# A change to a kernel

A Trainium2 kernel in raw Bass. Each change is traced through the code before it is run; then its result is given, and at the end why.

## The inputs

The reference program's inputs, by name, type and shape:

~~~text
x: float32 [16, 64, 256]
ctx_2048: float32 [16, 64, 256]
mask_BxS2_bk0: bool [16, 64]
g_xattn: float32 [2]
g_ffn: float32 [2]
L0_xattn_w: float32 [256]
L0_xattn_u: float32 [256]
L0_ffn_w_gate_up: float32 [2048, 256]
L0_ffn_w_proj: float32 [256, 1024]
L1_ffn_weight: float32 [256, 256]
L1_ffn_weight_scale: float32 []
L1_ffn_bias: float32 [256]
~~~

## The kernel

This version passes the check below. Parts that the changes do not touch are left out, as marked.

~~~python
from contextlib import ExitStack
import concourse.bass as bass
from concourse import mybir
from concourse.alu_op_type import AluOpType as ALU
ACT = mybir.ActivationFunctionType
AX_X = mybir.AxisListType.X
F32 = mybir.dt.float32
BF16 = mybir.dt.bfloat16
FP16 = mybir.dt.float16
U16 = mybir.dt.uint16
U32 = mybir.dt.uint32
U8 = mybir.dt.uint8
P = 128
LN_EPS = 1e-5
RMS_EPS = 2.0 ** -23
GROUP = 64
SCALE_MIN = 1e-8
WARM_UP = 10
WARM_LAST = 6
WARM_TURN = 8
BONUS_CAP = 60.0
FP8_MAX = 448.0
# ... lines 23 to 25 left out
MASKED = 1e30
def gated_blocks(nc, x, ctx_in, mask, g_xattn, g_ffn, w_decay, u_bonus, w_gate_up, w_proj,
                 w_lin, w_lin_scale, b_lin, out):
    B, T, C = x.shape
    H = w_proj.shape[1]
    NTOK = B * T
    TILES = NTOK // P
    CHUNKS = 2
    TPC = TILES // CHUNKS
    CT = TPC * P
    BPC = B // CHUNKS
    CH = C // P
    HT = H // P
    RG = 4
    PAIRS = 6
    UNITS = 2 * TILES
    PARTS = [(0, 2), (2, 2), (4, 2), (6, 1), (7, 1)]
    LOW_DVE = 8
    TANH_FROM = 11
    SPACE = [6, 7, 4, 5, 0]
    LAST = [(0, 2), (2, 2), (4, 2), (6, 1), (7, 1)]
    LAST_BANK = [1, 2, 3, 6, 5]
    X_PARTS = [(0, 2), (2, 2), (4, 2), (6, 2)]
    XN_BANKS = [(2, 3), (6, 7)]
    GU_PAIRS = 4
    QUANT_ORDER = [0, 1, 4, 2, 3, 5]
    REST_BANK = [6, 4, 6, 4, 6, 6]
    SCALE_ROWS = 24
    SCALE_ROW = [0, 8, 4, 12, 16, 20]
    BLOCKS = SCALE_ROWS // 2
    WARM_FRONT = 6
    WARM_ROWS = 16
    GUARD_ROWS = 65
    X_PIECES = [(0, 2), (2, 4), (4, 8)]
    WQ_GATE, WQ_UP, WQ_PROJ = [1, 4], [2, 5], [3, 6]
    assert (C, T, H, CT) == (256, 64, 1024, 512)
    with ExitStack() as ctx:
        def sb(name, shape, dt=F32):
            return ctx.enter_context(nc.sbuf_tensor(name, shape, dt))
        def sem(name):
            return ctx.enter_context(nc.semaphore(name))
        ps = ctx.enter_context(nc.psum_tensor("ps", [P, 8, 512], F32))
        xs = sb("xs", [P, TILES, C])
# ... lines 69 to 75 left out
        wabs = sb("wabs", [P, PAIRS, 1024], BF16)
        wscale = sb("wscale", [P, PAIRS, 1024], BF16)
        wmask = sb("wmask", [P, 2, 1024], BF16)
        wsign = sb("wsign", [P, 2, 1024], BF16)
        ident = sb("ident", [P, P])
        sign_bits = sb("sign_bits", [P, 1], U32)
        group_sum = sb("group_sum", [P, BLOCKS, SCALE_ROWS], BF16)
        group_spread = sb("group_spread", [SCALE_ROWS, BLOCKS, P], BF16)
        neg_bf = sb("neg_bf", [P, P], BF16)
        scales = sb("scales", [SCALE_ROWS, 512], BF16)
        scale_max = sb("scale_max", [16, 1])
        wu_row = sb("wu_row", [2, C])
        gate_row = sb("gate_row", [1, 5])
        dec_ones = sb("dec_ones", [P, BPC * (T + 1)])
        minus_half = sb("minus_half", [P, TPC])
        t_row = sb("t_row", [GUARD_ROWS, CT], BF16)
        ngrow = sb("ngrow", [1, C])
        ngres = sb("ngres", [1, C])
        ngres2 = sb("ngres2", [1, C], BF16)
# ... lines 95 to 100 left out
        tg = sb("tg", [P, 4])
# ... lines 102 to 106 left out
        stats = sb("stats", [P, TILES, 6])
        mv = sb("mv", [P, 4, TILES, 2])
# ... lines 109 to 138 left out
        E = sb("E", [P, TILES, P])
# ... lines 140 to 157 left out
        ET = wp_raw[:, 0, :]
# ... lines 159 to 163 left out
        res = xs
        in_x = [sem("in_x0"), sem("in_x1"), sem("in_x2")]
# ... lines 166 to 176 left out
        rest_ready = sem("rest_ready")
# ... lines 178 to 182 left out
        ident_ready = sem("ident_ready")
        const_ready = sem("const_ready")
        group_0 = sem("group_0")
        spread_0 = sem("spread_0")
        group_ready = sem("group_ready")
        edges_ready = sem("edges_ready")
        dec_0 = sem("dec_0")
        dec_ready = sem("dec_ready")
        cols_ready = sem("cols_ready")
        decay_exp = sem("decay_exp")
        tg_ready = sem("tg_ready")
        guard_rows = sem("guard_rows")
        GV_ready = sem("GV_ready")
        vT_ready = sem("vT_ready")
        kT_ready = sem("kT_ready")
        ctxT_ready = sem("ctxT_ready")
        G_ready = sem("G_ready")
        den_ready = sem("den_ready")
        ln_den = sem("ln_den")
        inv_ready = sem("inv_ready")
        scan_ready = sem("scan_ready")
# ... lines 204 to 208 left out
        y_ready = sem("y_ready")
        yT_ready = sem("yT_ready")
        res_ready = [sem(f"res_ready{i}") for i in range(4)]
        mv_ready = [sem(f"mv_ready{i}") for i in range(4)]
        ve_ready = sem("ve_ready")
        rstd_ready = [sem(f"rstd_ready{i}") for i in range(4)]
        xn_ready = [sem(f"xn_ready{i}") for i in range(4)]
        xn_ready_act = sem("xn_ready_act")
        own_v = sem("own_v")
# ... lines 218 to 263 left out
        wl_f = sem("wl_f")
# ... lines 265 to 283 left out
        ROW_GROUPS = [0, 2, 1, 3]
        def unit(n):
            if n < 2 * TPC:
                return n % TPC, n // TPC
            return n // 2, n % 2
        def proj_at(i):
            bank = (4, 4, 5, 5, 4, 4, 5, 0)[i]
            o = 0 if i >= 6 else (i % 2) * C
            return ps[:, bank, o:o + C]
        def xn_bank(k):
            return ps[:, XN_BANKS[k // 2][k % 2], :].rearrange("p (c t) -> p c t", c=CH)
        def part_tile(q, j):
            o = (j % 2) * C
            return ps[:, SPACE[q], o:o + C]
        def by_half(a):
            return a.rearrange("p (c t) -> p c t", c=CH)
        def last_tokens(k):
            first, n = LAST[k]
            return slice(first * P, (first + n) * P)
        def xqt_block(k):
            return xqt[:, :, last_tokens(k)]
        def xqa_block(k):
            return xqa[:, :, last_tokens(k)]
        def xq_block(k):
            return xq[:, :, last_tokens(k)]
# ... lines 309 to 330 left out
        def _(pool):
            own = [0]
            def link(ins):
                own[0] += 1
                ins.then_inc(own_p, 1)
                pool.wait_ge(own_p, own[0])
# ... lines 337 to 351 left out
            def power_and_shift(stage, first, n, count):
                tiles = slice(first, first + n)
                pool.wait_ge(mv_ready[stage], count)
                link(pool.tensor_scalar(ve[:, stage, tiles], mv[:, stage, tiles, 1], LN_EPS, 1.0, ALU.add, ALU.mult))
                pool.tensor_tensor(rstd[:, stage, tiles], ve[:, stage, tiles], minus_half[:, 0:n],
                                   ALU.pow).then_inc(rstd_ready[stage], 1)
                link(pool.tensor_scalar(nmean[:, tiles], mv[:, stage, tiles, 0], -1.0, 0.0, ALU.mult, ALU.add))
                pool.wait_ge(rstd_ready[stage], count)
                pool.tensor_tensor(shift[:, tiles], nmean[:, tiles], rstd[:, stage, tiles],
                                   ALU.mult).then_inc(shift_ready, 1)
            def power(stage, first, n, count):
                tiles = slice(first, first + n)
                pool.wait_ge(mv_ready[stage], count)
                link(pool.tensor_scalar(ve[:, stage, tiles], mv[:, stage, tiles, 1], LN_EPS, 1.0, ALU.add, ALU.mult))
                pool.tensor_tensor(rstd[:, stage, tiles], ve[:, stage, tiles], minus_half[:, 0:n],
                                   ALU.pow).then_inc(rstd_ready[stage], 1)
            def wkv_product(k):
                v = ctxT[:, k % CH, CT:NTOK].rearrange("p (b t) -> p b t", t=T)
                pool.wait_ge(ctxT_ready, k + 1)
                pool.wait_ge(G_ready, k + 1)
                pool.tensor_tensor(kv[:, k, 1, :, 1:T + 1], kv[:, k, 0, :, 1:T + 1], v, ALU.mult).then_inc(GV_ready, 1)
# ... lines 373 to 377 left out
            power_and_shift(1, 0, TPC, 1)
            pool.wait_ge(tg_ready, 2)
            pool.tensor_tensor(wls_tg[:, :], wls[:, :], tg[:, 3:4], ALU.mult).then_inc(wls_ready, 1)
            def weight_part(n):
                if n == 0:
                    pool.wait_ge(wl_f, 1)
                    ins = pool.tensor_scalar(wl_parts[:, 0, :, :], wl[:, :, :], 1.0, 0.0, ALU.mult, ALU.add)
                elif n == 1:
                    ins = pool.tensor_tensor(wl_res[:, 0, :, :], wl[:, :, :], wl_parts[:, 0, :, :], ALU.subtract)
                elif n == 2:
                    ins = pool.tensor_scalar(wl_parts[:, 1, :, :], wl_res[:, 0, :, :], 1.0, 0.0, ALU.mult, ALU.add)
                else:
                    ins = pool.tensor_tensor(wl_parts[:, 2, :, :], wl_res[:, 0, :, :], wl_parts[:, 1, :, :], ALU.subtract)
                ins.then_inc(wl_ready, 1)
            def mean_square(q):
                first, n = PARTS[q]
                tiles = slice(first, first + n)
                pool.wait_ge(sq_ready, 2 * (first + n) + (2 if q == 0 else 0))
                link(pool.tensor_tensor(msum[:, tiles], ssq[:, 0, tiles], ssq[:, 1, tiles], ALU.add))
                link(pool.tensor_scalar(msq[:, tiles], msum[:, tiles], 1.0 / H, rms_eps[:, 0:1], ALU.mult, ALU.add))
                link(pool.tensor_tensor(rinv[:, tiles], msq[:, tiles], minus_half[:, 0:n], ALU.pow))
                pool.tensor_scalar(rcoef[:, tiles], rinv[:, tiles], tg[:, 2:3], 0.0, ALU.mult,
                                   ALU.add).then_inc(rms_ready, 1)
# ... lines 401 to 407 left out
            pool.wait_ge(in_bias, 16)
            pool.tensor_scalar(bias_g[:, :], bias_bc[:, :], tg[:, 3:4], 0.0, ALU.mult, ALU.add).then_inc(bias_ready, 1)
            for n in range(4):
                if n > 0:
# ... lines 412 to 424 left out
        def _(act):
            act.dma_start(wu_row[0:1, :], w_decay.rearrange("(a c) -> a c", a=1)).then_inc(in_wu, 16)
            act.dma_start(wu_row[1:2, :], u_bonus.rearrange("(a c) -> a c", a=1)).then_inc(in_wu, 16)
            act.dma_start(gate_row[:, 0:2], g_xattn.rearrange("(a c) -> a c", a=1)).then_inc(in_gates, 16)
            act.dma_start(gate_row[:, 2:4], g_ffn.rearrange("(a c) -> a c", a=1)).then_inc(in_gates, 16)
            act.dma_start(gate_row[:, 4:5], w_lin_scale.rearrange("(a c) -> a c", a=1)).then_inc(in_gates, 16)
            act.preload_act_table_set("exp_and_others")
            act.wait_ge(gates_ps, 1)
            act.activation(tg[:, :], ps[:, 6, 0:4], ACT.Tanh).then_inc(tg_ready, 1)
            act.activation(wls[:, :], ps[:, 6, 4:5], ACT.Copy, scale=-1.0).then_inc(tg_ready, 1)
            act.preload_act_table_set("natural_log_exp_and_others")
            act.wait_ge(cols_ready, 2)
            act.activation(exp_out[:, :], exp_in[:, :], ACT.Exp).then_inc(decay_exp, 1)
            act.wait_ge(dec_0, 2)
            act.wait_ge(decay_exp, 1)
            for c in range(CH):
                act.activation(dec[:, c, :], dec_ones[:, :], ACT.Copy, scale=decay[:, c:c + 1]).then_inc(dec_ready, 1)
            def front_values(h):
                for c in range(CH):
                    act.wait_ge(vT_ready, CH * h + c + 1)
                    act.activation(ctxT[:, c, h * CT:(h + 1) * CT], ps[:, 2 + c, :], ACT.Copy).then_inc(ctxT_ready, 1)
            def front_keys(h):
                if h == 0:
                    act.wait_ge(edges_ready, 1)
                for c in range(CH):
                    k = CH * h + c
                    kps = ps[:, c, :].rearrange("p (b t) -> p b t", t=T)
                    act.wait_ge(kT_ready, k + 1)
                    act.activation(kv[:, k, 0, :, 1:T + 1], kps, ACT.Exp).then_inc(G_ready, 1)
            def invert(k):
                act.wait_ge(den_ready, k + 1)
                act.activation(den[:, k, :], den[:, k, :], ACT.Ln).then_inc(ln_den, 1)
                act.wait_ge(ln_den, k + 1)
                act.activation(den[:, k, :], den[:, k, :], ACT.Exp, scale=-1.0).then_inc(inv_ready, 1)
            def ln_apply(stage, first, n, count):
                act.wait_ge(shift_ready, count)
                for i in range(first, first + n):
                    ins = act.activation(xn[:, i, :], res[:, i, :], ACT.Identity, scale=rstd[:, stage, i:i + 1],
                                         bias=shift[:, i:i + 1])
                ins.then_inc(xn_ready_act, 1)
            def weights_in(p):
                act.wait_ge(wT_ps, p + 1)
                act.activation(wT[:, p, :], ps[:, 4 + 2 * (p % 2):6 + 2 * (p % 2), :].rearrange("p a b -> p (a b)"), ACT.Copy).then_inc(wT_ready, 1)
            def rest_in(n):
                p = QUANT_ORDER[n]
                bank = REST_BANK[n]
                act.wait_ge(rest_ps, n + 1)
                act.activation(wscale[:, p, :].rearrange("p (a b) -> p a b", a=2), ps[:, bank:bank + 2, :],
                               ACT.Copy).then_inc(rest_ready, 1)
            def xn_high(k):
                h, o = X_PARTS[k][0] // TPC, (X_PARTS[k][0] % TPC) * P
                act.wait_ge(xnT_ps, k + 1)
                act.activation(xhi[:, h, :, o:o + 2 * P], xn_bank(k), ACT.Copy).then_inc(xhi_ready, 1)
            def xn_low(k):
                h, o = X_PARTS[k][0] // TPC, (X_PARTS[k][0] % TPC) * P
                act.wait_ge(xleft_ps, k + 1)
                act.activation(xlo[:, h, :, o:o + 2 * P], xn_bank(k), ACT.Copy).then_inc(xlo_ready, 1)
            front_values(0)
            front_keys(0)
            weights_in(0)
            weights_in(1)
            front_values(1)
            weights_in(2)
            weights_in(3)
            invert(0)
            front_keys(1)
            weights_in(4)
            weights_in(5)
            invert(1)
            rest_in(0)
            rest_in(1)
            ln_apply(1, 0, TPC // 2, 1)
            rest_in(2)
            xn_high(0)
            xn_high(1)
            xn_low(0)
            xn_low(1)
            invert(2)
            invert(3)
            act.preload_act_table_set("silu_and_others")
            def silu(n):
                act.wait_ge(gate_ps, n + 1)
                if n >= 2:
                    act.wait_ge(h_ready, n - 1)
                if n < TANH_FROM:
                    act.activation(sil[:, n % 2, :], ps[:, 0, :], ACT.Silu).then_inc(sil_ready, 1)
                else:
                    act.activation(sil[:, n % 2, :], ps[:, 0, :], ACT.Tanh, scale=0.5).then_inc(th_ready, 1)
            def square(n):
                i, f = unit(n)
                act.wait_ge(h_ready, n + 1)
                act.activation(sq[:, n % 2, :], hbuf[:, n % 2, :], ACT.Square, accum_out=ssq[:, f, i:i + 1]).then_inc(sq_ready, 1)
            def h_high(n):
                act.wait_ge(hT_ps, n + 1)
                act.activation(hhi[:, n % 2, :], ps[:, 3, :], ACT.Copy).then_inc(hhi_ready, 1)
            def h_low(n):
                act.wait_ge(left_ps, n + 1)
                act.activation(hlo[:, n % 2, :], ps[:, 3, :], ACT.Copy).then_inc(hlo_ready, 1)
            def linear_weight():
                act.wait_ge(wlT_ps, 1)
                act.wait_ge(wls_ready, 1)
                act.activation(wl[:, :, :].rearrange("p c o -> p (c o)"), ps[:, 7, :], ACT.Copy,
                               scale=wls_tg[:, 0:1]).then_inc(wl_f, 1)
            def channels_in(out, q, ps_sem, done):
                first, n = PARTS[q]
                act.wait_ge(ps_sem, q + 1)
                act.activation(out[:, :, first * P:(first + n) * P],
                               ps[:, SPACE[q], 0:CH * n * P].rearrange("p (c t) -> p c t", c=CH), ACT.Copy).then_inc(done, 1)
            def softmax_exp(q):
                first, n = PARTS[q]
                act.wait_ge(scs_ready, q + 1)
                act.wait_ge(E_0, 1)
                for s in range(2):
                    r = slice(64 * s, 64 * s + 64)
                    act.activation(E[r, first:first + n, 64 * s:64 * s + 64], scs[r, first:first + n, :],
                                   ACT.Exp).then_inc(E_ready, 1)
            def attn_in(q):
                first, n = PARTS[q]
                act.wait_ge(ET_ps, q + 1)
                act.activation(ET[:, first * P:(first + n) * P], ps[:, SPACE[q], 0:n * P], ACT.Copy).then_inc(ET_ready, 1)
            for n in range(UNITS):
                if n == TANH_FROM:
# ... lines 547 to 599 left out
            def magnitude(k, scale):
                act.activation(xqa_block(k), xn3T[:, :, last_tokens(k)], ACT.Abs, scale=scale[:, 0:1]).then_inc(xqa_ready, 1)
            def scaled(k):
                act.activation(xqt_block(k), xn3T[:, :, last_tokens(k)], ACT.Copy, scale=finv[:, 0:1]).then_inc(xqv_ready, 1)
# ... lines 604 to 613 left out
        def _(pe):
            def front_values(h):
                pe.wait_ge(in_ctx[h], 16)
                for c in range(CH):
                    if h > 0:
                        pe.wait_ge(ctxT_ready, CH * (h - 1) + c + 1)
                    for i in range(TPC):
                        t = pe.transpose(ps[:, 2 + c, i * P:(i + 1) * P],
                                         ctx_sb[:, h * TPC + i, c * P:(c + 1) * P], ident[:, :])
                    t.then_inc(vT_ready, 1)
            def front_keys(h):
# ... lines 625 to 628 left out
                for c in range(CH):
# ... lines 630 to 634 left out
                    mm = pe.matmul(ps[:, c, :], ngparts[0:GUARD_ROWS, c * P:(c + 1) * P], t_row[0:GUARD_ROWS, :],
                                   start=False, stop=True, skip_group_check=True)
                    mm.then_inc(kT_ready, 1)
            def weight_transposes(p):
                if p < GU_PAIRS:
# ... lines 640 to 655 left out
            def weight_sums(p):
                if p == 0:
                    pe.wait_ge(wT_ready, PAIRS)
                    pe.wait_ge(group_ready, 2)
                pe.wait_ge(wabs_ready, p + 1)
                for a in range(2):
                    mm = pe.matmul(ps[0:SCALE_ROWS, 6, :], group_sum[:, SCALE_ROW[p] // 2 + a, :],
                                   wabs[:, p, a * 512:(a + 1) * 512], start=(p == 0 and a == 0),
                                   stop=(p == PAIRS - 1 and a == 1), skip_group_check=True)
                mm.then_inc(wsum_ps, 1)
            def weight_rest(n):
                p = QUANT_ORDER[n]
                if n == 0:
                    pe.wait_ge(wT_ready, PAIRS)
                    pe.wait_ge(spread_ready, 1)
                    pe.wait_ge(neg_ready, 2)
                if n >= 2:
                    pe.wait_ge(rest_ready, (0, 0, 1, 2, 3, 5)[n])
                pe.wait_ge(wsc_ready, 1)
                pe.wait_ge(wabs_ready, p + 1)
                for a in range(2):
                    bank = REST_BANK[n] + a
                    pe.matmul(ps[:, bank, :], group_spread[:, SCALE_ROW[p] // 2 + a, :], scales[:, :],
                              start=True, stop=False)
                    mm = pe.matmul(ps[:, bank, :], neg_bf[:, :], wabs[:, p, a * 512:(a + 1) * 512], start=False, stop=True)
                mm.then_inc(rest_ps, 1)
            def spread_scales():
                pe.wait_ge(scale_max_ready, 1)
                t = pe.transpose(ps[:, 1, 0:16], scale_max[:, :].broadcast_to([16, P]), ident[0:16, 0:16])
                t.then_inc(gspread_ps, 1)
            def spread_greatest():
                pe.wait_ge(xn3T_ready, 2)
                pe.wait_ge(amax_ready, 1)
                pe.transpose(ps[:, 7, 0:P], amax1[:, :].broadcast_to([P, P]), ident[:, :]).then_inc(aspread_ps, 1)
            def y_back(h):
                pe.wait_ge(y_ready, CH * (h + 1))
                if h == 0:
                    pe.wait_ge(ctxT_ready, CHUNKS * CH)
                else:
                    pe.wait_ge(rest_ready, PAIRS)
                    pe.wait_ge(wl_f, 1)
                for i in range(TPC):
                    for c in range(CH):
                        o = (i % 2) * C + c * P
                        t = pe.transpose(ps[:, XN_BANKS[h][i // 2], o:o + P], y[:, CH * h + c, i * P:(i + 1) * P], ident[:, :])
                    if i % 2:
                        t.then_inc(yT_ready, 1)
            def ffn_in(k):
                first, n = X_PARTS[k]
                bank = XN_BANKS[k // 2][k % 2]
                pe.wait_ge(res_ready[1], (1, 1, 2, 3)[k])
                if k == 0:
                    pe.wait_ge(xn_ready_act, 1)
                else:
                    pe.wait_ge(xn_ready[1], k)
                for c in range(CH):
                    for i in range(n):
                        o = (c * n + i) * P
                        t = pe.matmul(ps[:, bank, o:o + P], xn[:, first + i, c * P:(c + 1) * P], ident[:, :],
                                      start=(c == 0 and i == 0), stop=False, is_transpose=True, skip_group_check=True)
                t.then_inc(xnT_ps, 1)
            def ffn_in_left(k):
                first, n = X_PARTS[k]
                h, o = first // TPC, (first % TPC) * P
                pe.wait_ge(xhi_ready, k + 1)
                pe.matmul(xn_bank(k), neg_ident[:, :], xhi[:, h, :, o:o + n * P], start=False, stop=True,
                          skip_group_check=True).then_inc(xleft_ps, 1)
            def channel_major(stage, q, ready):
                first, n = PARTS[q]
                if stage == 2:
                    pe.wait_ge(xn_ready[2], q + 1)
                    if q < 2:
                        pe.wait_ge(xlo_ready, q + 3)
                elif q < 2:
                    pe.wait_ge(xn_ready_act, q + 2)
                else:
                    pe.wait_ge(xn_ready[3], q - 1)
                for c in range(CH):
                    for i in range(n):
                        o = (c * n + i) * P
                        t = pe.transpose(ps[:, SPACE[q], o:o + P], xn[:, first + i, c * P:(c + 1) * P], ident[:, :])
                t.then_inc(ready, 1)
            def products(n, up):
                i, f = unit(n)
                h, o = i // TPC, (i % TPC) * P
                bank = 1 + n % 2 if up else 0
                for c in range(CH):
                    w = wT[:, 2 * f + up, c * 512:(c + 1) * 512]
                    pe.matmul(ps[:, bank, :], xhi[:, h, c, o:o + P], w, start=(c == 0), stop=False)
                    mm = pe.matmul(ps[:, bank, :], xlo[:, h, c, o:o + P], w, start=False, stop=(c == CH - 1))
                return mm
            def gate(n):
                if n == 0:
                    pe.wait_ge(G_ready, CHUNKS * CH)
                    pe.wait_ge(xlo_ready, 1)
                    pe.wait_ge(wq_ready, WQ_GATE[0])
                if n == 2:
                    pe.wait_ge(xlo_ready, 2)
                if n == TPC:
                    pe.wait_ge(wq_ready, WQ_GATE[1])
                if n == 2 * TPC:
                    pe.wait_ge(xlo_ready, 3)
                if n == 3 * TPC:
                    pe.wait_ge(xlo_ready, 4)
                if n >= 1:
                    pe.wait_ge(sil_ready, n)
                products(n, 0).then_inc(gate_ps, 1)
            def up(n):
                if n == 0:
                    pe.wait_ge(wq_ready, WQ_UP[0])
                    pe.wait_ge(gmax_done, 1)
                if n == TPC:
                    pe.wait_ge(wq_ready, WQ_UP[1])
                if n >= 2:
                    pe.wait_ge(h_ready, n - 1)
                products(n, 1).then_inc(up_ps, 1)
            def h_back(n):
                pe.wait_ge(h_ready, n + 1)
                if n >= 1:
                    pe.wait_ge(hlo_ready, n)
                for j in range(4):
                    t = pe.matmul(ps[:, 3, j * P:(j + 1) * P], hbuf[:, n % 2, j * P:(j + 1) * P], ident[:, :],
                                  start=(j == 0), stop=False, is_transpose=True, skip_group_check=True)
                t.then_inc(hT_ps, 1)
            def h_left(n):
                pe.wait_ge(hhi_ready, n + 1)
                pe.matmul(ps[:, 3, :], neg_ident[:, :], hhi[:, n % 2, :], start=False, stop=True,
                          skip_group_check=True).then_inc(left_ps, 1)
            def project(n):
                i, f = unit(n)
                if n == 0:
                    pe.wait_ge(rest_ready, 4)
                    pe.wait_ge(wT_ready, PAIRS)
                    pe.wait_ge(wq_ready, WQ_PROJ[0])
                if n == TPC:
                    pe.wait_ge(wq_ready, WQ_PROJ[1])
                if n == 8:
                    pe.wait_ge(res_ready[2], 1)
                if n == 12:
                    pe.wait_ge(res_ready[2], 2)
                if n == 14:
                    pe.wait_ge(sil_ready, UNITS)
# ... lines 798 to 804 left out
                if f == 1:
                    mm.then_inc(proj_ps, 1)
            def scores(q):
                first, n = PARTS[q]
                pe.wait_ge(qT_ready, q + 1)
                for i in range(n):
                    for s in range(2):
                        r = (first + i) * P + 64 * s
                        for c in range(CH):
                            mm = pe.matmul(ps[64 * s:64 * s + 64, SPACE[q], i * T:(i + 1) * T],
                                           qT[:, c, r:r + 64], ctxT[:, c, r:r + 64],
                                           start=(c == 0), stop=(c == CH - 1))
                mm.then_inc(sc_ps, 1)
            def probs_back(q):
                first, n = PARTS[q]
                pe.wait_ge(E_ready, 2 * (q + 1))
                pe.wait_ge(sc_read, q + 1)
                for i in range(n):
                    t = pe.transpose(ps[:, SPACE[q], i * P:(i + 1) * P], E[:, first + i, :], ident[:, :])
                t.then_inc(ET_ps, 1)
            def attend(q):
                first, n = PARTS[q]
                pe.wait_ge(ET_ready, q + 1)
                for i in range(n):
                    mm = pe.matmul(part_tile(q, i), ET[:, (first + i) * P:(first + i + 1) * P],
                                   ctx_sb[:, first + i, :], start=True, stop=True)
                mm.then_inc(att_ps, 1)
            def linear_weight():
                pe.wait_ge(in_wlin, 16)
                pe.wait_ge(rest_ready, PAIRS)
                for c in range(CH):
                    for o in range(2):
                        t = pe.transpose(ps[:, 7, c * C + o * P:c * C + (o + 1) * P],
                                         wlin_raw[:, o, c * P:(c + 1) * P], ident[:, :])
                t.then_inc(wlT_ps, 1)
            def residual_back(k):
                first, n = LAST[k]
                pe.wait_ge(res_ready[3], k + 1)
                if k == 0:
                    pe.wait_ge(bias_ready, 1)
# ... lines 845 to 854 left out
                for i in range(n):
                    pe.matmul(ps[:, LAST_BANK[k], i * C:(i + 1) * C], ident[:, :], res[:, first + i, :], start=False,
                              stop=False, skip_group_check=True)
            def keep_warm(n, bank, data):
                if bank == 7:
                    pe.wait_ge(xn3T_ready, 2)
                if bank == 4:
                    pe.wait_ge(xn3T_ready, 3)
                for _ in range(n):
                    pe.matmul(ps[:, bank, :], neg_bf[:, :], data[:, 0, 0:512], start=True, stop=True)
            pe.wait_ge(ident_ready, 1)
            for _ in range(WARM_ROWS):
                pe.transpose(ps[:, 7, 0:P], ident[:, :], ident[:, :])
# ... lines 868 to 879 left out
            pe.wait_ge(cols_ready, 2)
            pe.wait_ge(tg_ready, 2)
            weight_transposes(0)
            weight_transposes(1)
            front_values(1)
            weight_transposes(2)
            weight_transposes(3)
            front_keys(1)
            weight_transposes(4)
            weight_transposes(5)
            pe.wait_ge(neg_ready, 2)
            pe.wait_ge(wabs_ready, 1)
            pe.wait_ge(G_ready, CHUNKS * CH)
            keep_warm(WARM_FRONT, 0, wabs)
            for p in range(PAIRS):
                weight_sums(p)
            y_back(0)
            for n in range(4):
                weight_rest(n)
            spread_scales()
            ffn_in(0)
            ffn_in(1)
            ffn_in_left(0)
            ffn_in_left(1)
            for n in range(UNITS + 2):
                if n < UNITS:
# ... lines 906 to 981 left out
        def _(dve):
            own = [0]
            def step(ins):
                own[0] += 1
                ins.then_inc(own_v, 1)
                return own[0]
            def after(count):
                dve.wait_ge(own_v, count)
            def ln_stats(stage, first, n):
                last = None
                for i in range(first, first + n):
                    if stage == 0 and (i, i + 2) in X_PIECES:
                        dve.wait_ge(in_x[i // 2], 16)
                    now = step(dve.bn_stats(stats[:, i, :], res[:, i, :]))
                    if i > first:
                        after(last)
                        step(dve.bn_aggr(mv[:, stage, i - 1, :], stats[:, i - 1, :]))
                    last = now
                after(last)
                dve.bn_aggr(mv[:, stage, first + n - 1, :], stats[:, first + n - 1, :]).then_inc(mv_ready[stage], 1)
            def ln_apply(stage, first, n, count):
                dve.wait_ge(mv_ready[stage], count)
                dve.wait_ge(rstd_ready[stage], count)
                for i in range(first, first + n):
                    ins = dve.tensor_scalar(xn[:, i, :], res[:, i, :], mv[:, stage, i, 0:1], rstd[:, stage, i:i + 1],
                                            ALU.subtract, ALU.mult)
                ins.then_inc(xn_ready[stage], 1)
            def wkv_product(k):
                h, c = k // CH, k % CH
                v = ctxT[:, c, h * CT:(h + 1) * CT].rearrange("p (b t) -> p b t", t=T)
                dve.wait_ge(ctxT_ready, k + 1)
                dve.wait_ge(G_ready, k + 1)
                dve.tensor_tensor(kv[:, k, 1, :, 1:T + 1], kv[:, k, 0, :, 1:T + 1], v, ALU.mult).then_inc(GV_ready, 1)
            def wkv_scan(k):
                c = k % CH
                if k < CH:
                    dve.wait_ge(dec_ready, c + 1)
                dve.wait_ge(GV_ready, k + 1)
                for w in range(2):
                    scan = dve.tensor_tensor_scan(sums[:, k, w, :, :].rearrange("p b t -> p (b t)"), dec[:, c, :],
                                                  kv[:, k, w, :, :].rearrange("p b t -> p (b t)"), 0.0, ALU.mult, ALU.add)
                scan.then_inc(scan_ready, 1)
            def wkv_bonus(k):
                c = k % CH
                dve.wait_ge(scan_ready, k + 1)
                for w in range(2):
                    ins = dve.scalar_tensor_tensor(out=ratio[:, w, k, :].rearrange("p (b t) -> p b t", t=T),
                                                   in0=kv[:, k, w, :, 1:T + 1], scalar=gain[:, c:c + 1],
                                                   in1=sums[:, k, w, :, 0:T], op0=ALU.mult, op1=ALU.add)
                    ins.then_inc(den_ready if w == 0 else Rv_ready, 1)
            def den_scan(k):
                dve.wait_ge(G_ready, k + 1)
                dve.tensor_tensor_scan(sums[:, k, 0, :, :].rearrange("p b t -> p (b t)"), dec[:, k % CH, :],
                                       kv[:, k, 0, :, :].rearrange("p b t -> p (b t)"), 0.0, ALU.mult,
                                       ALU.add).then_inc(den_scanned, 1)
            def den_bonus(k):
                c = k % CH
                dve.wait_ge(den_scanned, k - CH + 1)
                dve.scalar_tensor_tensor(out=den[:, k, :].rearrange("p (b t) -> p b t", t=T),
                                         in0=kv[:, k, 0, :, 1:T + 1], scalar=gain[:, c:c + 1],
                                         in1=sums[:, k, 0, :, 0:T], op0=ALU.mult, op1=ALU.add).then_inc(den_ready, 1)
            def num_scan(k):
                dve.wait_ge(GV_ready, k + 1)
                dve.tensor_tensor_scan(sums[:, k, 1, :, :].rearrange("p b t -> p (b t)"), dec[:, k % CH, :],
                                       kv[:, k, 1, :, :].rearrange("p b t -> p (b t)"), 0.0, ALU.mult,
                                       ALU.add).then_inc(scan_ready, 1)
            def num_bonus(k):
                c = k % CH
                dve.wait_ge(scan_ready, k + 1)
                dve.scalar_tensor_tensor(out=y[:, k, :].rearrange("p (b t) -> p b t", t=T),
                                         in0=kv[:, k, 1, :, 1:T + 1], scalar=gain[:, c:c + 1],
                                         in1=sums[:, k, 1, :, 0:T], op0=ALU.mult, op1=ALU.add).then_inc(Rv_ready, 1)
            def wkv(k):
                wkv_product(k)
                wkv_scan(k)
                wkv_bonus(k)
            def wkv_out(k):
                dve.wait_ge(Rv_ready, k + 1)
                dve.wait_ge(inv_ready, k + 1)
                dve.tensor_tensor(y[:, k, :], y[:, k, :], den[:, k, :], ALU.mult).then_inc(y_ready, 1)
            def residual(stage, first, n, src, coef, count):
                for i in range(n):
                    ins = dve.scalar_tensor_tensor(out=res[:, first + i, :], in0=src(i),
                                                   scalar=coef(first + i), in1=res[:, first + i, :],
                                                   op0=ALU.mult, op1=ALU.add)
                ins.then_inc(res_ready[stage], 1)
                dve.wait_ge(res_ready[stage], count)
            def mix_out():
                dve.wait_ge(tg_ready, 1)
                dve.wait_ge(yT_ready, 2)
                residual(1, 0, TPC, lambda i: ps[:, XN_BANKS[0][i // 2], (i % 2) * C:(i % 2 + 1) * C], lambda i: tg[:, 0:1], 1)
            def mix_pair(k):
                dve.wait_ge(yT_ready, k + 1)
                residual(1, 2 * k, 2, lambda i: ps[:, XN_BANKS[1][k - 2], i * C:(i + 1) * C], lambda i: tg[:, 0:1], k)
            def weights_abs(p):
                dve.wait_ge(wT_ready, p + 1)
                dve.tensor_scalar(wabs[:, p, :].bitcast(U16), wT[:, p, :].bitcast(U16), 0x7FFF, None,
                                  ALU.bitwise_and).then_inc(wabs_ready, 1)
            def weights_scale():
                dve.wait_ge(wsum_ps, PAIRS)
                dve.tensor_scalar(scales[:, :], ps[0:SCALE_ROWS, 6, :], 1.0 / GROUP, SCALE_MIN,
                                  ALU.mult, ALU.max).then_inc(wsc_ready, 1)
            def greatest_scales():
                dve.wait_ge(wsc_ready, 1)
                dve.tensor_reduce(scale_max[:, :], scales[0:16, :], AX_X, ALU.max).then_inc(scale_max_ready, 1)
            def quant_sign(p):
                n = QUANT_ORDER.index(p)
                b = n % 2
                dve.wait_ge(wmag_ready, n + 1)
                dve.scalar_tensor_tensor(out=wT[:, p, :].bitcast(U32), in0=wT[:, p, :].bitcast(U32), scalar=sign_bits[:, 0:1],
                                         in1=wmask[:, b, :].bitcast(U32), op0=ALU.bitwise_and,
                                         op1=ALU.bitwise_or).then_inc(wq_ready, 1)
            def quant_here_0(p):
                n = QUANT_ORDER.index(p)
                b = n % 2
                dve.wait_ge(rest_ready, n + 1)
                if n >= 2:
                    dve.wait_ge(wq_ready, n - 1)
                dve.tensor_tensor(wsign[:, b, :], wscale[:, p, :], wabs[:, p, :], ALU.is_lt).then_inc(own_mask, 1)
                dve.tensor_tensor(wmask[:, b, :], wabs[:, p, :], wscale[:, p, :], ALU.add).then_inc(own_mask, 1)
            def quant_here_1(p):
                n = QUANT_ORDER.index(p)
                b = n % 2
                dve.wait_ge(own_mask, 2 * n + 2)
                dve.tensor_tensor(wmask[:, b, :], wmask[:, b, :], wsign[:, b, :], ALU.mult).then_inc(wmag_ready, 1)
            def quant_here(p):
                quant_here_0(p)
                quant_here_1(p)
            def gate_product(n):
                b = n % 2
                dve.wait_ge(th_ready, n - TANH_FROM + 1)
                dve.scalar_tensor_tensor(out=sil[:, b, :], in0=sil[:, b, :], scalar=1.0, in1=ps[:, 0, :],
                                         op0=ALU.add, op1=ALU.mult).then_inc(sil_ready, 1)
            def h_low(n):
                dve.wait_ge(hhi_ready, n + 1)
                dve.tensor_tensor(hlo[:, n % 2, :], ps[:, 3, :], hhi[:, n % 2, :], ALU.subtract).then_inc(hlo_ready, 1)
# ... lines 1118 to 1130 left out
            def ffn_out(q):
                first, n = PARTS[q]
                dve.wait_ge(rms_ready, q + 1)
                dve.wait_ge(proj_ps, first + n)
                residual(2, first, n, lambda i: proj_at(first + i), lambda i: rcoef[:, i:i + 1], q + 1)
# ... lines 1136 to 1149 left out
            def masks():
                dve.wait_ge(in_mask, 32)
                dve.tensor_scalar(mask_f[:, :, :], mask_u8[:, :, :], 1.0, 0.0, ALU.mult, ALU.add).then_inc(mask_f_ready, 1)
                dve.memset(E[:, :, :], 0.0).then_inc(E_0, 1)
                dve.wait_ge(mask_f_ready, 1)
                dve.tensor_scalar(mask_add[:, :, :], mask_f[:, :, :], -1.0, MASKED, ALU.add, ALU.mult).then_inc(mask_ready, 1)
            def softmax_out(q):
                first, n = PARTS[q]
                tiles = slice(first, first + n)
                dve.wait_ge(E_ready, 2 * (q + 1))
                after(step(dve.tensor_reduce(ssum[:, tiles], E[:, tiles, :], AX_X, ALU.add)))
                after(step(dve.reciprocal(sinv[:, tiles], ssum[:, tiles])))
                after(step(dve.scalar_tensor_tensor(out=scoef[:, tiles], in0=sinv[:, tiles], scalar=tg[:, 1:2],
                                                    in1=valid[:, tiles], op0=ALU.mult, op1=ALU.mult)))
            def attn_out(q):
                first, n = PARTS[q]
                dve.wait_ge(att_ps, q + 1)
                residual(3, first, n, lambda j: part_tile(q, j), lambda i: scoef[:, i:i + 1], q + 1)
            def part_stats(stage, q):
                ln_stats(stage, *PARTS[q])
            def part_apply(stage, q):
                ln_apply(stage, *PARTS[q], q + 1)
            def greatest(q):
                first, n = PARTS[q]
                if q < 2:
                    dve.wait_ge(xn_ready_act, q + 2)
                else:
                    dve.wait_ge(xn_ready[3], q - 1)
                return step(dve.tensor_reduce(amax[:, q:q + 1], xn[:, first:first + n, :].rearrange("p i c -> p (i c)"),
                                              AX_X, ALU.max, apply_absolute_value=True))
            dve.memset(sign_bits[:, :], 0x80008000)
            dve.memset(group_spread[:, :, :], 0.0).then_inc(spread_0, 1)
            dve.memset(ngparts[:, :], 0.0).then_inc(guard_rows, 1)
            dve.memset(group_sum[:, :, :], 0.0).then_inc(group_0, 1)
            dve.wait_ge(group_0, 1)
            diagonal = group_sum.rearrange("p k m -> p (k m)")
            for s in range(2):
                dve.memset(diagonal[64 * s:64 * s + 64, s:s + (BLOCKS - 1) * (SCALE_ROWS + 2) + 1:SCALE_ROWS + 2],
                           1.0).then_inc(group_ready, 1)
            dve.wait_ge(ident_ready, 1)
            dve.tensor_scalar(neg_ident[:, :], ident[:, :], -1.0, None, ALU.mult).then_inc(neg_ready, 1)
            dve.tensor_scalar(neg_bf[:, :], ident[:, :], -1.0, None, ALU.mult).then_inc(neg_ready, 1)
            def power_of_two():
                dve.wait_ge(gspread_ps, 1)
                dve.tensor_reduce(gmax_all[:, :], ps[:, 1, 0:16].rearrange("p (g n) -> p g n", g=2), AX_X,
                                  ALU.max).then_inc(gmax_done, 1)
                dve.wait_ge(gmax_done, 1)
                after(step(dve.tensor_tensor(prod[:, :], gmax_all[:, 0:1], gmax_all[:, 1:2], ALU.mult)))
                after(step(dve.tensor_scalar(pexp[:, :].bitcast(mybir.dt.uint32), prod[:, :].bitcast(mybir.dt.uint32),
                                             0x7F800000, None, ALU.bitwise_and)))
                after(step(dve.reciprocal(prod[:, :], pexp[:, :])))
                after(step(dve.tensor_scalar(pscale[:, :], prod[:, :], 0.25, None, ALU.mult)))
                dve.tensor_scalar(rms_eps[:, :], pscale[:, :], pscale[:, 0:1], RMS_EPS, ALU.mult, ALU.mult)
# ... lines 1203 to 1207 left out
            n1 = step(dve.tensor_scalar(guard[:, :], wcol, 0.0, None, ALU.max))
            dve.tensor_scalar(exp_in[:, 0:CH], wcol, 0.0, None, ALU.min).then_inc(cols_ready, 1)
            dve.tensor_scalar(ngrow[:, :], wu_row[0:1, :], -1.0, 0.0, ALU.mult, ALU.min).then_inc(guard_rows, 1)
            after(n1)
# ... lines 1212 to 1224 left out
            ln_apply(0, 0, TPC, 1)
            dve.wait_ge(in_x[2], 16)
            ln_stats(0, TPC, TPC)
            wkv(0)
            ln_apply(0, TPC, TPC, 2)
            weights_abs(0)
            wkv(1)
            weights_abs(1)
            wkv_out(0)
            for p in range(2, PAIRS):
                weights_abs(p)
            wkv_out(1)
            den_scan(2)
            weights_scale()
            mix_out()
            ln_stats(1, 0, TPC)
            den_bonus(2)
            greatest_scales()
            ln_apply(1, TPC // 2, TPC // 2, 1)
            den_scan(3)
            den_bonus(3)
            quant_here(0)
            quant_sign(0)
            quant_here(1)
            quant_sign(1)
            power_of_two()
            for n in range(UNITS):
                ffn_mul(n)
# ... lines 1253 to 1284 left out
                if n == 8:
                    part_apply(2, 0)
                    masks()
                    dve.tensor_reduce(valid[:, :], mask_f[:, :, :], AX_X, ALU.max)
                    dve.tensor_scalar(pscale_half[:, :], pscale[:, :], 0.5, None, ALU.mult).then_inc(halved, 1)
                if n == 9:
                    ffn_out(1)
# ... lines 1292 to 1360 left out
_INS = ['x', 'ctx_2048', 'mask_BxS2_bk0', 'g_xattn', 'g_ffn', 'L0_xattn_w', 'L0_xattn_u', 'L0_ffn_w_gate_up',
        'L0_ffn_w_proj', 'L1_ffn_weight', 'L1_ffn_weight_scale', 'L1_ffn_bias']
_OUTS = [((16, 64, 256), 'float32')]
def kernel(**inputs):
# ... lines 1365 to 1370 left out
    for name in _INS:
# ... lines 1372 to 1375 left out
        args.append(nc.dram_tensor(f"in_{name}_dram", a.shape, _mybir.dt.from_np(a.dtype), kind="ExternalInput").ap())
    for i, (shape, dtype) in enumerate(_OUTS):
        dt = _mybir.dt.from_np(_np.dtype(dtype))
        args.append(nc.dram_tensor(f"out_{i}_dram", shape, dt, kind="ExternalOutput").ap())
# ... lines 1380 to 1384 left out
~~~

## The check

Each version is built for the chip and then run in the instruction-level simulator with its race detector on. The run must end, and the outputs must be finite and agree with the reference within bounds. A version can fail by a data race, a semaphore race, a deadlock, NaN or inf, wrong values, a read of memory that it has not written, or a refusal by the build. The simulator fills memory that was never written with NaN and refuses most reads of bytes that still belong to an earlier tile.

## Change 1, to the kernel above

~~~diff
--- before.py
+++ after.py
@@ -82,6 +82,7 @@
         group_sum = sb("group_sum", [P, BLOCKS, SCALE_ROWS], BF16)
         group_spread = sb("group_spread", [SCALE_ROWS, BLOCKS, P], BF16)
         neg_bf = sb("neg_bf", [P, P], BF16)
+        ident_tg = sb("ident_tg", [P, P])
         scales = sb("scales", [SCALE_ROWS, 512], BF16)
         scale_max = sb("scale_max", [16, 1])
         wu_row = sb("wu_row", [2, C])
@@ -191,6 +192,9 @@
         cols_ready = sem("cols_ready")
         decay_exp = sem("decay_exp")
         tg_ready = sem("tg_ready")
+        ident_tg_ready = sem("ident_tg_ready")
+        mix_ps = sem("mix_ps")
+        mix_ready = sem("mix_ready")
         guard_rows = sem("guard_rows")
         GV_ready = sem("GV_ready")
         vT_ready = sem("vT_ready")
@@ -433,6 +437,9 @@
             act.activation(tg[:, :], ps[:, 6, 0:4], ACT.Tanh).then_inc(tg_ready, 1)
             act.activation(wls[:, :], ps[:, 6, 4:5], ACT.Copy, scale=-1.0).then_inc(tg_ready, 1)
             act.preload_act_table_set("natural_log_exp_and_others")
+            act.wait_ge(ident_ready, 1)
+            act.wait_ge(tg_ready, 1)
+            act.activation(ident_tg[:, :], ident[:, :], ACT.Copy, scale=tg[:, 0:1]).then_inc(ident_tg_ready, 1)
             act.wait_ge(cols_ready, 2)
             act.activation(exp_out[:, :], exp_in[:, :], ACT.Exp).then_inc(decay_exp, 1)
             act.wait_ge(dec_0, 2)
@@ -471,6 +478,9 @@
                 act.wait_ge(rest_ps, n + 1)
                 act.activation(wscale[:, p, :].rearrange("p (a b) -> p a b", a=2), ps[:, bank:bank + 2, :],
                                ACT.Copy).then_inc(rest_ready, 1)
+            def mix_in(b):
+                act.wait_ge(mix_ps, b + 1)
+                act.activation(res[:, 2 * b:2 * b + 2, :].rearrange("p i c -> p (i c)"), ps[:, b, :], ACT.Copy).then_inc(mix_ready, 1)
             def xn_high(k):
                 h, o = X_PARTS[k][0] // TPC, (X_PARTS[k][0] % TPC) * P
                 act.wait_ge(xnT_ps, k + 1)
@@ -491,9 +501,13 @@
             weights_in(4)
             weights_in(5)
             invert(1)
+            mix_in(0)
+            mix_in(1)
             rest_in(0)
             rest_in(1)
-            ln_apply(1, 0, TPC // 2, 1)
+            act.wait_ge(mix_ready, 2)
+            ln_apply(1, 0, 2, 1)
+            ln_apply(1, 2, 2, 1)
             rest_in(2)
             xn_high(0)
             xn_high(1)
@@ -689,25 +703,41 @@
                 pe.transpose(ps[:, 7, 0:P], amax1[:, :].broadcast_to([P, P]), ident[:, :]).then_inc(aspread_ps, 1)
             def y_back(h):
                 pe.wait_ge(y_ready, CH * (h + 1))
-                if h == 0:
-                    pe.wait_ge(ctxT_ready, CHUNKS * CH)
-                else:
-                    pe.wait_ge(rest_ready, PAIRS)
-                    pe.wait_ge(wl_f, 1)
+                pe.wait_ge(rest_ready, PAIRS)
+                pe.wait_ge(wl_f, 1)
                 for i in range(TPC):
                     for c in range(CH):
                         o = (i % 2) * C + c * P
                         t = pe.transpose(ps[:, XN_BANKS[h][i // 2], o:o + P], y[:, CH * h + c, i * P:(i + 1) * P], ident[:, :])
                     if i % 2:
                         t.then_inc(yT_ready, 1)
+            def mix_x():
+                pe.wait_ge(in_x[0], 16)
+                pe.wait_ge(in_x[1], 16)
+                pe.wait_ge(G_ready, CHUNKS * CH)
+                for i in range(TPC):
+                    o = (i % 2) * C
+                    pe.matmul(ps[:, i // 2, o:o + C], ident[:, :], xs[:, i, :], start=(i % 2 == 0), stop=False,
+                              skip_group_check=True)
+            def mix_y():
+                pe.wait_ge(y_ready, CH)
+                pe.wait_ge(ident_tg_ready, 1)
+                for i in range(TPC):
+                    for c in range(CH):
+                        o = (i % 2) * C + c * P
+                        mm = pe.matmul(ps[:, i // 2, o:o + P], y[:, c, i * P:(i + 1) * P], ident_tg[:, :], start=False,
+                                       stop=(i % 2 == 1 and c == CH - 1), skip_group_check=True)
+                    if i % 2:
+                        mm.then_inc(mix_ps, 1)
             def ffn_in(k):
                 first, n = X_PARTS[k]
                 bank = XN_BANKS[k // 2][k % 2]
-                pe.wait_ge(res_ready[1], (1, 1, 2, 3)[k])
-                if k == 0:
-                    pe.wait_ge(xn_ready_act, 1)
+                if k < 2:
+                    pe.wait_ge(ctxT_ready, CHUNKS * CH)
+                    pe.wait_ge(xn_ready_act, k + 1)
                 else:
-                    pe.wait_ge(xn_ready[1], k)
+                    pe.wait_ge(res_ready[1], k - 1)
+                    pe.wait_ge(xn_ready[1], k - 1)
                 for c in range(CH):
                     for i in range(n):
                         o = (c * n + i) * P
@@ -727,7 +757,7 @@
                     if q < 2:
                         pe.wait_ge(xlo_ready, q + 3)
                 elif q < 2:
-                    pe.wait_ge(xn_ready_act, q + 2)
+                    pe.wait_ge(xn_ready_act, q + 3)
                 else:
                     pe.wait_ge(xn_ready[3], q - 1)
                 for c in range(CH):
@@ -746,7 +776,8 @@
                 return mm
             def gate(n):
                 if n == 0:
-                    pe.wait_ge(G_ready, CHUNKS * CH)
+                    pe.wait_ge(mix_ready, 2)
+                    pe.wait_ge(mv_ready[1], 1)
                     pe.wait_ge(xlo_ready, 1)
                     pe.wait_ge(wq_ready, WQ_GATE[0])
                 if n == 2:
@@ -890,10 +921,10 @@
             pe.wait_ge(neg_ready, 2)
             pe.wait_ge(wabs_ready, 1)
             pe.wait_ge(G_ready, CHUNKS * CH)
-            keep_warm(WARM_FRONT, 0, wabs)
+            mix_x()
             for p in range(PAIRS):
                 weight_sums(p)
-            y_back(0)
+            mix_y()
             for n in range(4):
                 weight_rest(n)
             spread_scales()
@@ -1066,13 +1097,22 @@
                                                    op0=ALU.mult, op1=ALU.add)
                 ins.then_inc(res_ready[stage], 1)
                 dve.wait_ge(res_ready[stage], count)
-            def mix_out():
-                dve.wait_ge(tg_ready, 1)
-                dve.wait_ge(yT_ready, 2)
-                residual(1, 0, TPC, lambda i: ps[:, XN_BANKS[0][i // 2], (i % 2) * C:(i % 2 + 1) * C], lambda i: tg[:, 0:1], 1)
+            def mix_stats():
+                last = None
+                for i in range(TPC):
+                    if i % 2 == 0:
+                        dve.wait_ge(mix_ps, i // 2 + 1)
+                    o = (i % 2) * C
+                    now = step(dve.bn_stats(stats[:, i, :], ps[:, i // 2, o:o + C]))
+                    if i > 0:
+                        after(last)
+                        step(dve.bn_aggr(mv[:, 1, i - 1, :], stats[:, i - 1, :]))
+                    last = now
+                after(last)
+                dve.bn_aggr(mv[:, 1, TPC - 1, :], stats[:, TPC - 1, :]).then_inc(mv_ready[1], 1)
             def mix_pair(k):
-                dve.wait_ge(yT_ready, k + 1)
-                residual(1, 2 * k, 2, lambda i: ps[:, XN_BANKS[1][k - 2], i * C:(i + 1) * C], lambda i: tg[:, 0:1], k)
+                dve.wait_ge(yT_ready, k - 1)
+                residual(1, 2 * k, 2, lambda i: ps[:, XN_BANKS[1][k - 2], i * C:(i + 1) * C], lambda i: tg[:, 0:1], k - 1)
             def weights_abs(p):
                 dve.wait_ge(wT_ready, p + 1)
                 dve.tensor_scalar(wabs[:, p, :].bitcast(U16), wT[:, p, :].bitcast(U16), 0x7FFF, None,
@@ -1172,7 +1212,7 @@
             def greatest(q):
                 first, n = PARTS[q]
                 if q < 2:
-                    dve.wait_ge(xn_ready_act, q + 2)
+                    dve.wait_ge(xn_ready_act, q + 3)
                 else:
                     dve.wait_ge(xn_ready[3], q - 1)
                 return step(dve.tensor_reduce(amax[:, q:q + 1], xn[:, first:first + n, :].rearrange("p i c -> p (i c)"),
@@ -1236,11 +1276,9 @@
             wkv_out(1)
             den_scan(2)
             weights_scale()
-            mix_out()
-            ln_stats(1, 0, TPC)
+            mix_stats()
             den_bonus(2)
             greatest_scales()
-            ln_apply(1, TPC // 2, TPC // 2, 1)
             den_scan(3)
             den_bonus(3)
             quant_here(0)
~~~

### Trace

1. Hunks in order.
- Allocations: SBUF `ident_tg` [P, P] fp32; semaphores `ident_tg_ready`, `mix_ps`, `mix_ready`.
- ACT prologue: writes `ident_tg` from `ident`, scaled by `tg[:, 0:1]`.
- ACT `mix_in(b)`: PSUM bank b into `res` tiles 2b, 2b+1. ACT takes over stage-1 normalisation of tiles 2 and 3.
- PE: `y_back` loses its h == 0 branch. `mix_x` and `mix_y` build x + tg·y in banks 0 and 1. `ffn_in` gets new waits.
- PE `channel_major`: `xn_ready_act` goes from q + 2 to q + 3. `gate(0)`: `G_ready` is replaced by `mix_ready` and `mv_ready[1]`.
- PE main line: `keep_warm` and `y_back(0)` give way to `mix_x` and `mix_y`.
- DVE: `mix_out` becomes `mix_stats`, reading banks 0 and 1. `mix_pair` counts drop by one. `greatest` uses q + 3. The second-half `ln_apply` goes.

2. Is `ident_tg` written from ready data? ACT waits `ident_ready` 1 and `tg_ready` 1. Both `tg_ready` increments come from ACT, the first from the Tanh that writes `tg`, and the Trainium skill's PSUM page says the ScalarE queue is strict FIFO, so count 1 means Tanh. The scale is an fp32 [P, 1] operand, the form `dec` also uses. PE waits `ident_tg_ready` 1 in `mix_y`. The buffer costs 512 bytes per partition; the SBUF total cannot be formed.

3. Is the arithmetic right? In `mix_x`, `ident` is stationary and `xs[:, i, :]` is moving, so the result is tile i, tokens by 256 channels, at bank i // 2, offset 0 or 256. In `mix_y`, stationary `y[:, c, i*P:(i+1)*P]` is channels by tokens and the moving operand is tg times identity, so the result is tg·y with tokens on partitions, at offset (i % 2)·256 + c·128. For i=0 the columns are 0:128 and 128:256, for i=1 256:384 and 384:512, and for i=3 bank 1 at 256:512. The sum equals the old residual. All operands are fp32 and the output is 512 fp32 per bank, one bank.

4. Do the written-bits hold? For i=0, `start=True` clears bank 0 and writes columns 0:256. For i=1, `start=False` meets clear bits in 256:512 and overwrites. Tiles 2 and 3 do the same in bank 1. Between `mix_x` and `mix_y` only `weight_sums` runs on PE, in bank 6, so no start touches banks 0 and 1. All of `mix_y` has `start=False` onto set bits and accumulates. The rule of one first matmul per bank is kept.

5. Are banks 0 and 1 free, and is x still original, when `mix_x` runs? `pe.wait_ge(G_ready, CHUNKS * CH)` is 4, the last exp out of bank 1 in ACT's `front_keys(1)`. The x tiles 0 to 3 arrive under `in_x[0]` and `in_x[1]`, both waited for at 16. Only `mix_in` rewrites those tiles early, and it waits for `mix_ps`.

6. Does `mix_in` overwrite `res` under a reader? `mix_ps` 1 comes after `mix_x` in PE order; matmuls complete in order. `mix_y` also needs `y_ready` 2, from DVE's `wkv_out(1)`, issued after `ln_apply(0, 0, TPC, 1)`, so DVE's stage-0 reads are over. ACT's own reads follow `act.wait_ge(mix_ready, 2)`. The later DVE `ffn_out(0)` waits `proj_ps` 2, which PE raises after `gate(0)` has waited for `mix_ready` 2. Ordered.

7. Who next writes bank 1? `spread_scales` transposes into `ps[:, 1, 0:16]`, waiting only for `scale_max_ready`. DVE's reads of bank 1 are closed: `greatest_scales` comes after `mix_stats`, whose bn_stats results are waited on through `own_v`. What of ACT's `mix_in(1)`? Before `spread_scales`, PE runs `weight_rest(3)`, which waits for `rest_ready` (0, 0, 1, 2, 3, 5)[3] = 2. That increment is `rest_in(1)`, queued on ACT after `mix_in(1)`. The FIFO gives the order, so the write cannot meet the ACT read.

8. Bank 0 is next written by `gate(0)`: `mix_ready` 2 covers ACT and `mv_ready[1]` 1 covers DVE. `up(0)` in bank 1 keeps `gmax_done`, after `spread_scales`.

9. Can ACT and DVE meet in a bank? `mix_in(0)` and `mix_stats` for tiles 0 and 1 are both released by `mix_ps` 1, and both read bank 0; likewise bank 1 at count 2. No semaphore separates the two readers. The PSUM page reports that simultaneous ScalarE and VectorE reads of one bank × quadrant raise `PSUM_COLLISION` on silicon, reads against reads included. As memory ordering the pair is harmless, since neither alters the bytes. Whether the detector counts two reads as a bank conflict is not settled by any printed line. This stays open as the main risk.

10. Are the removed waits replaced? `y_back(0)` waited for `ctxT_ready` 4 to free banks 2 and 3; `ffn_in(k<2)` now waits for it. The old `res_ready[1]` wait protected DVE reads of banks 2 and 3, which no longer exist. `mix_out` waited for `tg_ready` on DVE; later DVE use of `tg` follows `wT_ready`, raised by ACT after Tanh.

11. Counts. `y_back` for h=1 raises `yT_ready` to 1 and 2, and `mix_pair(2)`, `mix_pair(3)` wait for 1 and 2. `res_ready[1]` becomes 1, then 2, matching `ffn_in(2)` and `ffn_in(3)`. `xn_ready[1]` loses its first increment and the waits become 1 and 2. `xn_ready_act` is 1 and 2 in stage 1, so stage-3 parts 0 and 1 are 3 and 4, matching q + 3 in both places. The callers of `y_back(1)` and the later `ln_apply` are left out.

12. Does ACT have statistics for tiles 2 and 3? Pool's `power_and_shift(1, 0, TPC, 1)` covers four tiles and raises `shift_ready` after `rstd`. Both ACT calls wait for count 1. `mix_stats` fills `mv[:, 1, 0:4]` with the same chain as `ln_stats`; bn_stats takes a single fp32 PSUM input of 256. The xn slots' earlier PE readers come before `mix_y` on PE.

13. Deadlock? ACT: `invert(1)` lets DVE do `wkv_out(1)`, giving `y_ready` 2. PE passes `weight_sums` on `wabs_ready` 6, raised before `wkv_out(1)`, then `mix_y` raises `mix_ps`. ACT does `mix_in`, then `rest_in(0)` on `weight_rest(0)`, which needs DVE's `weights_scale`, ahead of `mix_stats`. `weight_rest(2)` needs `rest_ready` 1 and `weight_rest(3)` needs 2; both come before ACT's `ln_apply`. `ln_apply` needs `mv_ready[1]`, raised by DVE from `mix_ps`, and Pool. Then `ffn_in(0)` runs. No cycle appears.

14. Weighing: values, counts and write orderings close. The riskiest write, `spread_scales` into bank 1, is closed against ACT's read by `pe.wait_ge(rest_ready, (0, 0, 1, 2, 3, 5)[n])`. The remaining doubt is the unordered ACT and DVE reads of banks 0 and 1, a possible bank conflict but not a data hazard. A pass is expected, with B as the likeliest failure.

Verdict before the run: it passes the check (chance of passing: 75 in 100).

### Result

The version failed with a data race.

~~~text
PsumBankConflict: PSUM bank conflict (core 0): Activation READ(ps) and the earlier DVE READ(ps) both use PSUM bank 0, partitions 0-31, and nothing orders them: the earlier instruction is DVE instruction #64 and engine Activation is only synchronized with DVE instructions through #60.
Prior Instruction I-1571 : DVE BNStats out=[dt.float32@stats_set+6:[[48, 128], [1, 6]]] in=[dt.float32@ps_set+256:[[4096, 128], [1, 256]]]  update:S[own_v]++1
Current Instruction I-284 : ACT Activation wait:S[mix_ps]>=1 out=[dt.float32@xs_set:[[2048, 128], [1, 512]]] in=[dt.float32@ps_set:[[4096, 128], [1, 512]], 0, 1, 0] func=ActivationFunctionType.Copy  update:S[mix_ready]++1
~~~

## Trying a fix

Step 9 located this: DVE #64, tile 1's `bn_stats` at `ps_set+256`, and `mix_in(0)` share bank 0 under `mix_ps`; ACT knows DVE only through #60. Bank 1 repeats it. The statistics need `mix_ready` per bank, leaving ACT's `rest_in` unblocked.

~~~diff
--- before.py
+++ after.py
@@ -1102,5 +1102,5 @@
                 for i in range(TPC):
                     if i % 2 == 0:
-                        dve.wait_ge(mix_ps, i // 2 + 1)
+                        dve.wait_ge(mix_ready, i // 2 + 1)
                     o = (i % 2) * C
                     now = step(dve.bn_stats(stats[:, i, :], ps[:, i // 2, o:o + C]))
~~~

Each `bn_stats` now follows the ACT read of its bank; `mix_in` itself waits for `mix_ps`, so the matmul results stay ordered too. Counts 1 and 2 come from two ACT instructions in order. No cycle appears: `mix_in` needs `y_ready` 2 and the weight sums, all issued before `mix_stats`. No space is added. The left-out callers of `mix_pair` and `ln_apply`, whose counts moved, remain the main risk of a hidden second fault. Chance of passing: 85 in 100.

The patched version passed the check.

The pass confirms that `mix_ready` orders both pairs of readers; nothing was run on a chip. The patch cures the fault and gives up only the overlap of ACT's copy and DVE's statistics on the same bank. Of `ln_apply`, the counts that moved are those it raises: DVE's `xn_ready[1]` lost an increment and ACT's `xn_ready_act` gained one. The counts that its calls wait for stay.

## Why change 1 failed

By the Trainium skill's PSUM page, two engines must not be in one bank × 32-partition quadrant together, read against read included. On a chip, reads that overlap in time would raise `PSUM_COLLISION`, status 1004, and the readers mostly get wrong data. Before the change DVE alone read the transposed `y` in banks 2 and 3; `ffn_in` waited for `res_ready[1]` before refilling them for ACT.

The trace in hindsight. Step 9 found the exact pair: "No semaphore separates the two readers." The failure was in the judgement: it held that whether the detector counts two reads "is not settled by any printed line", and step 14 ranked this as "a possible bank conflict but not a data hazard" and forecast a pass. Yet the PSUM page, cited in step 9, counts reads against reads, so a bank conflict was the outcome to forecast. Step 9's "As memory ordering the pair is harmless" also set aside that the page reports wrong data for colliding readers.

Step 1 says the `mix_pair` counts drop by one; that holds for the `res_ready[1]` count (k to k - 1), but the `yT_ready` wait drops by two (k + 1 to k - 1). Step 11 has the right values. Step 13's order is right, and the patched version keeps it free of cycles.

To carry over. When a change lets two of TensorE, ScalarE and VectorE access the same PSUM bank × quadrant, check that some wait orders the two accesses, even if both only read.
